# A change to a kernel

A Trainium2 kernel in raw Bass. Each change is traced through the code before it is run; then its result is given, and at the end why.

## The inputs

From the reference program:

~~~python
kernel_name = 'mk_adj_preln_d1_adj_r2_3eb7bd'
_drawn_inputs = setup_inputs
def setup_inputs(seed: int=0):
    np.random.seed(seed)
    _w = jnp.asarray
    def _rec_inputs():
        import jax
        import jax.numpy as jnp
        _gk = jax.random.key(seed)
        x = -0.0002928 + 1 * jax.random.normal(jax.random.fold_in(_gk, 1), (4096, 256), jnp.float32)
        _w = (1.0 + jnp.arange(4096, dtype=jnp.float32)) ** (-0.5)
        _w = _w / _w.mean()
        _pij = jnp.clip(0.000976562 * _w[:, None] * _w[None, :], 0.0, 1.0)
        _a = jax.random.uniform(jax.random.fold_in(_gk, 2), (4096, 4096)) < _pij
        adj = _a.astype(jnp.int32)
        return (x, adj)
    x, adj = _rec_inputs()
    def _L0_gnn_setup():
        import jax, jax.numpy as jnp
        import numpy as np
        N, D_IN, D_OUT = (4096, 256, 256)
        key = jax.random.key(seed)
        ks = jax.random.split(key, 8)
        scale_in = 1.0 / np.sqrt(D_IN)
        scale_cat = 1.0 / np.sqrt(2 * D_OUT)
        return {'x': jax.random.normal(ks[0], (N, D_IN), dtype=jnp.float32), 'adj': jax.random.randint(ks[1], (N, N), 0, 2, dtype=jnp.int32), 'W_self': jax.random.uniform(ks[2], (D_IN, D_OUT), jnp.float32, -scale_in, scale_in), 'b_self': jax.random.uniform(ks[3], (D_OUT,), jnp.float32, -scale_in, scale_in), 'W_nb': jax.random.uniform(ks[4], (D_IN, D_OUT), jnp.float32, -scale_in, scale_in), 'b_nb': jax.random.uniform(ks[5], (D_OUT,), jnp.float32, -scale_in, scale_in), 'W_comb': jax.random.uniform(ks[6], (2 * D_OUT, D_OUT), jnp.float32, -scale_cat, scale_cat), 'b_comb': jax.random.uniform(ks[7], (D_OUT,), jnp.float32, -scale_cat, scale_cat)}
    _L0_gnn_all = _L0_gnn_setup()
    _L0_gnn_in = {k: v for k, v in _L0_gnn_all.items() if k in ('W_self', 'b_self', 'W_nb', 'b_nb', 'W_comb', 'b_comb')}
    del _L0_gnn_all
    return {'x': x, 'adj': adj, 'L0_gnn_W_self': _L0_gnn_in['W_self'], 'L0_gnn_b_self': _L0_gnn_in['b_self'], 'L0_gnn_W_nb': _L0_gnn_in['W_nb'], 'L0_gnn_b_nb': _L0_gnn_in['b_nb'], 'L0_gnn_W_comb': _L0_gnn_in['W_comb'], 'L0_gnn_b_comb': _L0_gnn_in['b_comb']}
def setup_inputs(seed=0):
    import zlib
    import numpy as np
    out = dict(_drawn_inputs(seed))
    spreads = {}
    factors = {'L0_gnn_b_self': 5.977, 'L0_gnn_b_nb': 5.284, 'L0_gnn_b_comb': 3.14}
    for name, (base, spread) in spreads.items():
        noise = np.random.default_rng([zlib.crc32(name.encode()), seed]).standard_normal(out[name].shape)
        drawn = base * np.exp(spread * noise) if base else spread * noise
        out[name] = jnp.asarray(drawn.astype(out[name].dtype))
    for name, factor in factors.items():
        out[name] = (out[name] * factor).astype(out[name].dtype)
    return out
~~~

## The kernel

This version passes the check below.

~~~python
from contextlib import ExitStack
import concourse.bass as bass
from concourse import mybir
ALU = mybir.AluOpType
ACT = mybir.ActivationFunctionType
F32 = mybir.dt.float32
F16 = mybir.dt.float16
I32 = mybir.dt.int32
P = 128
EPS = 1e-5
LIMIT = 1024.0
MAGNITUDE = 0x7FFFFFFF
EXPONENT = 0x7F800000
INVERSE = 254 << 23
TINY = 1e-30
GROUP = 4
BODY = 8
MASKS = 4
RAWS = 2 * MASKS
Z_BANKS = 4
WARM_UP = 10
def gnn_kernel(nc, x, adj_t, w_self_t, w_nb_t, w_comb, b_hidden, b_comb, out):
    N, D = x.shape
    T = N // P
    KC = D // P
    HALF = T * P // 2
    DW = D + 1
    PITCH = D + 8
    x_dram = x.rearrange("(p t) d -> p t d", p=P)
    out_dram = out.rearrange("(p t) d -> p t d", p=P)
    with ExitStack() as ctx:
        def sb(name, shape, dt):
            return ctx.enter_context(nc.sbuf_tensor(name, shape, dt))
        def psum(name, shape, dt):
            return ctx.enter_context(nc.psum_tensor(name, shape, dt))
        def sem(name):
            return ctx.enter_context(nc.semaphore(name))
        x_sb = sb("x_sb", [P, T, D], F32)
        s_sb = sb("s_sb", [P, T, D], F32)
        z_hi = sb("z_hi", [P, T, PITCH], F16)
        z_lo = sb("z_lo", [P, T, D], F16)
        raw = sb("raw", [P, RAWS, HALF], I32)
        mask = sb("mask", [P, MASKS, 2 * HALF], F16)
        mask_halves = mask[:, :, :].rearrange("p s (e n) -> p (s e) n", e=2)
        w_fold = sb("w_fold", [P, KC, 2 * D], F32)
        unscale = sb("unscale", [P, D], F32)
        bias = sb("bias", [P, D], F32)
        ident = sb("ident", [P, P], F32)
        ones = sb("ones", [P, P], F32)
        h = sb("h", [P, 2, D], F32)
        h_t = sb("h_t", [P, 2, KC, P], F32)
        moments = sb("moments", [P, GROUP, 6], F32)
        mean_sum = sb("mean_sum", [P, GROUP], F32)
        mean_gap = sb("mean_gap", [P, GROUP], F32)
        square_sum = sb("square_sum", [P, GROUP], F32)
        within = sb("within", [P, GROUP], F32)
        between = sb("between", [P, GROUP], F32)
        var_eps = sb("var_eps", [P, GROUP], F32)
        std = sb("std", [P, GROUP], F32)
        r0 = sb("r0", [P, GROUP], F32)
        newton_a = sb("newton_a", [P, GROUP], F32)
        newton_b = sb("newton_b", [P, GROUP], F32)
        rstd = sb("rstd", [P, 2, GROUP], F32)
        shift = sb("shift", [P, 2, GROUP], F32)
        deg = sb("deg", [P, 1], F32)
        rdeg = sb("rdeg", [P, 1], F32)
        mean_nb = sb("mean_nb", [P, D], F32)
        pre = sb("pre", [P, D], F32)
        b_cols = sb("b_cols", [P, 2 * KC], F32)
        w_stage = mask[:, MASKS - 1, :].bitcast(F32)
        ws_t = w_stage[:, 0:KC * D].rearrange("p (c n) -> p c n", c=KC)
        wn_t = w_stage[:, KC * D:2 * KC * D].rearrange("p (c n) -> p c n", c=KC)
        wc = w_stage[:, 2 * KC * D:4 * KC * D].rearrange("p (c n) -> p c n", c=2 * KC)
        stage2 = mask[:, MASKS - 2, :].bitcast(F32)
        abs_wn = stage2[:, 0:KC * D].rearrange("p (c n) -> p c n", c=KC)
        b_wide = stage2[:, KC * D:KC * D + 2 * KC * P].rearrange("p (c n) -> p c n", c=2 * KC)
        b_comb_bc = stage2[:, 5 * D:6 * D]
        share = stage2[:, 6 * D:7 * D]
        rescale = stage2[:, 7 * D:8 * D]
        acc = [psum(f"acc{i}", [P, 512], F32) for i in range(2)]
        ps_ht = [psum(f"ps_ht{i}", [P, 512], F32) for i in range(2)]
        ps_zs = [psum(f"ps_zs{i}", [P, 512], F32) for i in range(Z_BANKS)]
        ps_wn, ps_ws = ps_zs[0:KC], ps_zs[KC:2 * KC]
        ps_colsum, ps_bias = acc
        x_landed = [sem(f"x_landed{i}") for i in range(2)]
        wn_landed = sem("wn_landed")
        ws_landed = sem("ws_landed")
        biases_landed = sem("biases_landed")
        early_landed = [sem(f"early_landed{i}") for i in range(2)]
        raw_landed = [sem(f"raw_landed{i}") for i in range(RAWS)]
        ident_zero = sem("ident_zero")
        ident_ready = sem("ident_ready")
        degree_ones_ready = sem("degree_ones_ready")
        ones_ready = sem("ones_ready")
        b_wide_ready = sem("b_wide_ready")
        wn_folded = sem("wn_folded")
        ws_folded = sem("ws_folded")
        ws_ready = sem("ws_ready")
        abs_ready = sem("abs_ready")
        colsum_ready = sem("colsum_ready")
        share_ready = sem("share_ready")
        unscale_ready = sem("unscale_ready")
        rescale_ready = sem("rescale_ready")
        bias_summed = sem("bias_summed")
        bias_ready = sem("bias_ready")
        wn_ready = sem("wn_ready")
        moments_ready = sem("moments_ready")
        sums_ready = sem("sums_ready")
        parts_ready = sem("parts_ready")
        var_ready = sem("var_ready")
        std_ready = sem("std_ready")
        r0_ready = sem("r0_ready")
        newton_a_ready = sem("newton_a_ready")
        newton_b_ready = sem("newton_b_ready")
        rstd_ready = sem("rstd_ready")
        shift_ready = sem("shift_ready")
        h_ready = sem("h_ready")
        ht_in_psum = sem("ht_in_psum")
        ht_ready = sem("ht_ready")
        zs_in_psum = sem("zs_in_psum")
        zs_copied = sem("zs_copied")
        zs_taken = sem("zs_taken")
        bias_added = sem("bias_added")
        converted = sem("converted")
        tile_summed = sem("tile_summed")
        deg_ready = sem("deg_ready")
        rdeg_ready = sem("rdeg_ready")
        acc_taken = sem("acc_taken")
        pre_ready = sem("pre_ready")
        out_ready = sem("out_ready")
        stored = sem("stored")
        def row(tensor, t):
            if isinstance(t, int):
                return tensor[:, t, :]
            return tensor[:, bass.ds(t, 1), :].rearrange("p a n -> p (a n)")
        block = ctx.enter_context(nc.Block())
        @block.sync
        def _(sp):
            def load_x(group):
                tiles = slice(group * GROUP, (group + 1) * GROUP)
                sp.dma_start(x_sb[:, tiles, :], x_dram[:, tiles, :]).then_inc(x_landed[group % 2], 16)
            wc_dram = w_comb.rearrange("(c p) n -> p c n", p=P)
            sp.dma_start(wn_t, w_nb_t.rearrange("(c p) n -> p c n", p=P)).then_inc(wn_landed, 16)
            sp.dma_start(wc[:, KC:2 * KC, :], wc_dram[:, KC:2 * KC, :]).then_inc(wn_landed, 16)
            load_x(0)
            sp.dma_start(b_cols[:, :], b_hidden).then_inc(biases_landed, 16)
            sp.dma_start(b_comb_bc, b_comb.broadcast_to([P, D])).then_inc(biases_landed, 16)
            sp.dma_start(ws_t, w_self_t.rearrange("(c p) n -> p c n", p=P)).then_inc(ws_landed, 16)
            sp.dma_start(wc[:, 0:KC, :], wc_dram[:, 0:KC, :]).then_inc(ws_landed, 16)
            load_x(1)
            for group in range(2, T // GROUP):
                sp.wait_ge(x_landed[group % 2], 16 * (group // 2))
                load_x(group)
            for half in range(RAWS):
                if half >= 2:
                    sp.wait_ge(early_landed[half % 2], 16 * (half // 2))
                sp.dma_start(raw[:, half, :], adj_t[half]).then_inc(early_landed[half % 2], 16)
            with sp.Fori(1, T // MASKS) as turn:
                for slot in range(RAWS):
                    sp.wait_ge(converted, turn * RAWS + (slot + 1 - RAWS))
                    sp.dma_start(raw[:, slot, :],
                                 adj_t[bass.ds(turn * RAWS + slot, 1)].rearrange("a p n -> p (a n)")
                                 ).then_inc(raw_landed[slot], 16)
        @block.gpsimd
        def _(pool):
            nc.gpsimd.memset(ident[:], 0.0).then_inc(ident_zero, 1)
            pool.wait_ge(ident_zero, 1)
            nc.gpsimd.affine_select(out=ident[:], in_=ident[:], compare_op=ALU.not_equal, fill=1.0, base=0,
                                    pattern=[[-1, P]], channel_multiplier=1).then_inc(ident_ready, 1)
            nc.gpsimd.memset(z_hi[:, :, D:DW], 1.0).then_inc(degree_ones_ready, 1)
            pool.wait_ge(ones_ready, 1)
            pool.wait_ge(biases_landed, 2 * 16)
            for c in range(2 * KC):
                last = nc.gpsimd.tensor_scalar(b_wide[:, c, :], ones[:], b_cols[:, c:c + 1], None, ALU.mult)
            last.then_inc(b_wide_ready, 1)
            pool.wait_ge(bias_ready, 1)
            def add_bias(t):
                pool.wait_ge(zs_copied, t + 1)
                nc.gpsimd.tensor_tensor(row(s_sb, t), row(s_sb, t), bias[:], ALU.add).then_inc(bias_added, 1)
            with pool.Fori(0, T) as t:
                add_bias(t)
        @block.scalar
        def _(act):
            def normalise(t, k):
                pair, q = k // GROUP, k % GROUP
                nc.scalar.activation(h[:, k % 2, :], row(x_sb, t), ACT.Relu, bias=shift[:, pair, q:q + 1],
                                     scale=rstd[:, pair, q:q + 1]).then_inc(h_ready, 1)
            def take_ht(t, b):
                act.wait_ge(ht_in_psum, t + 1)
                nc.scalar.copy(h_t[:, b].rearrange("p c n -> p (c n)"), ps_ht[b][:, 0:D]).then_inc(ht_ready, 1)
            def copy_zs(t, b):
                act.wait_ge(zs_in_psum, t + 1)
                nc.scalar.copy(row(z_hi, t)[:, 0:D], ps_zs[b][:, 0:D])
                nc.scalar.copy(row(s_sb, t), ps_zs[b][:, D:2 * D]).then_inc(zs_copied, 1)
            def project(turn):
                peeled = isinstance(turn, int)
                for k in range(BODY):
                    t = turn * BODY + k
                    if k % GROUP == 0:
                        group = turn * (BODY // GROUP) + k // GROUP
                        act.wait_ge(var_ready, group + 1)
                        nc.scalar.activation(std[:], var_eps[:], ACT.Sqrt).then_inc(std_ready, 1)
                        act.wait_ge(shift_ready, group + 1)
                    if not peeled or k >= 2:
                        act.wait_ge(ht_in_psum, t - 1)
                    normalise(t, k)
                    if not peeled or k >= 3:
                        act.wait_ge(zs_in_psum, t - 2)
                    if not peeled or k >= 1:
                        take_ht(t - 1, (k - 1) % 2)
                    if peeled and k == 0:
                        act.wait_ge(ws_folded, 1)
                        for c in range(KC):
                            last = nc.scalar.copy(w_fold[:, c, D:2 * D], ps_ws[c][:, 0:D])
                        last.then_inc(ws_ready, 1)
                    if not peeled or k >= 2:
                        copy_zs(t - 2, (k - 2) % Z_BANKS)
            project(0)
            with act.Fori(1, T // BODY) as turn:
                project(turn)
            act.wait_ge(zs_in_psum, T - 2)
            take_ht(T - 1, 1)
            copy_zs(T - 2, (T - 2) % Z_BANKS)
            copy_zs(T - 1, (T - 1) % Z_BANKS)
            with act.Fori(0, T // MASKS - 1) as turn:
                act.wait_ge(out_ready, (turn + 1) * MASKS)
                act.dma_start(out_dram[:, bass.ds(turn * MASKS, MASKS), :],
                              x_sb[:, bass.ds(turn * MASKS, MASKS), :]).then_inc(stored, 16)
            for t in range(T - MASKS, T):
                act.wait_ge(out_ready, t + 1)
                act.dma_start(out_dram[:, t, :], x_sb[:, t, :]).then_inc(stored, 16)
            act.wait_ge(stored, 16 * (T // MASKS - 1 + MASKS))
        @block.vector
        def _(dve):
            def variance(group):
                for q in range(GROUP):
                    last = nc.vector.bn_stats(moments[:, q, :], row(x_sb, group * GROUP + q))
                last.then_inc(moments_ready, 1)
                dve.wait_ge(moments_ready, group + 1)
                nc.vector.tensor_tensor(mean_sum[:], moments[:, :, 1], moments[:, :, 4], ALU.add)
                nc.vector.tensor_tensor(mean_gap[:], moments[:, :, 1], moments[:, :, 4], ALU.subtract)
                nc.vector.tensor_tensor(square_sum[:], moments[:, :, 2], moments[:, :, 5],
                                        ALU.add).then_inc(sums_ready, 1)
                dve.wait_ge(sums_ready, group + 1)
                nc.vector.tensor_scalar(within[:], square_sum[:], 1.0 / D, EPS, ALU.mult, ALU.add)
                nc.vector.scalar_tensor_tensor(out=between[:], in0=mean_gap[:], scalar=0.25, in1=mean_gap[:],
                                               op0=ALU.mult, op1=ALU.mult).then_inc(parts_ready, 1)
                dve.wait_ge(parts_ready, group + 1)
                nc.vector.tensor_tensor(var_eps[:], within[:], between[:], ALU.add).then_inc(var_ready, 1)
            def normaliser(group, pair, peeled):
                dve.wait_ge(std_ready, group + 1)
                nc.vector.reciprocal(r0[:], std[:]).then_inc(r0_ready, 1)
                dve.wait_ge(r0_ready, group + 1)
                nc.vector.tensor_tensor(newton_a[:], var_eps[:], r0[:], ALU.mult).then_inc(newton_a_ready, 1)
                dve.wait_ge(newton_a_ready, group + 1)
                nc.vector.scalar_tensor_tensor(out=newton_b[:], in0=newton_a[:], scalar=-0.5, in1=r0[:],
                                               op0=ALU.mult, op1=ALU.mult).then_inc(newton_b_ready, 1)
                dve.wait_ge(newton_b_ready, group + 1)
                if not peeled:
                    dve.wait_ge(h_ready, (group - 1) * GROUP)
                nc.vector.scalar_tensor_tensor(out=rstd[:, pair, :], in0=newton_b[:], scalar=1.5, in1=r0[:],
                                               op0=ALU.add, op1=ALU.mult).then_inc(rstd_ready, 1)
                dve.wait_ge(rstd_ready, group + 1)
                nc.vector.scalar_tensor_tensor(out=shift[:, pair, :], in0=mean_sum[:], scalar=-0.5,
                                               in1=rstd[:, pair, :], op0=ALU.mult,
                                               op1=ALU.mult).then_inc(shift_ready, 1)
            def low_part(group):
                for q in range(GROUP):
                    t, b = group * GROUP + q, q % Z_BANKS
                    dve.wait_ge(zs_copied, t + 1)
                    nc.vector.tensor_tensor(row(z_lo, t), ps_zs[b][:, 0:D], row(z_hi, t)[:, 0:D],
                                            ALU.subtract).then_inc(zs_taken, 1)
            def to_mask(half):
                nc.vector.tensor_scalar(row(mask_halves, half), row(raw, half), 0, None,
                                        ALU.is_gt).then_inc(converted, 1)
            nc.vector.memset(ones[:], 1.0).then_inc(ones_ready, 1)
            dve.wait_ge(x_landed[0], 16)
            variance(0)
            dve.wait_ge(wn_folded, 1)
            for c in range(KC):
                last = nc.vector.tensor_scalar(abs_wn[:, c, :].bitcast(I32), ps_wn[c][:, 0:D].bitcast(I32),
                                               MAGNITUDE, None, ALU.bitwise_and)
            last.then_inc(abs_ready, 1)
            normaliser(0, 0, True)
            dve.wait_ge(colsum_ready, 1)
            nc.vector.tensor_scalar(share, ps_colsum[:, 0:D], TINY, 1.0 / LIMIT,
                                    ALU.max, ALU.mult).then_inc(share_ready, 1)
            dve.wait_ge(share_ready, 1)
            nc.vector.tensor_scalar(unscale[:].bitcast(I32), share.bitcast(I32), EXPONENT, None,
                                    ALU.bitwise_and).then_inc(unscale_ready, 1)
            dve.wait_ge(unscale_ready, 1)
            nc.vector.tensor_scalar(rescale.bitcast(I32), unscale[:].bitcast(I32), -1.0, float(INVERSE),
                                    ALU.mult, ALU.add).then_inc(rescale_ready, 1)
            dve.wait_ge(rescale_ready, 1)
            for c in range(KC):
                last = nc.vector.tensor_tensor(w_fold[:, c, 0:D], ps_wn[c][:, 0:D], rescale, ALU.mult)
            last.then_inc(wn_ready, 1)
            dve.wait_ge(bias_summed, 1)
            nc.vector.tensor_tensor(bias[:], ps_bias[:, 0:D], b_comb_bc, ALU.add).then_inc(bias_ready, 1)
            dve.wait_ge(x_landed[1], 16)
            variance(1)
            normaliser(1, 1, True)
            low_part(0)
            dve.wait_ge(early_landed[0], 16)
            to_mask(0)
            with dve.Fori(1, T // BODY) as turn:
                dve.wait_ge(x_landed[0], turn * 16 + 16)
                variance(turn * 2)
                normaliser(turn * 2, 0, False)
                dve.wait_ge(early_landed[1], turn * 16)
                to_mask(turn * 2 - 1)
                low_part(turn * 2 - 1)
                dve.wait_ge(x_landed[1], turn * 16 + 16)
                variance(turn * 2 + 1)
                normaliser(turn * 2 + 1, 1, False)
                dve.wait_ge(early_landed[0], turn * 16 + 16)
                to_mask(turn * 2)
                low_part(turn * 2)
            low_part(T // GROUP - 1)
            dve.wait_ge(early_landed[1], 16 * RAWS // 2)
            to_mask(RAWS - 1)
            dve.wait_ge(bias_added, T)
            def finish(t, b):
                dve.wait_ge(tile_summed, t + 1)
                nc.vector.tensor_scalar(deg[:], acc[b][:, D:DW], 1.0, None, ALU.max).then_inc(deg_ready, 1)
                dve.wait_ge(deg_ready, t + 1)
                nc.vector.reciprocal(rdeg[:], deg[:]).then_inc(rdeg_ready, 1)
                dve.wait_ge(rdeg_ready, t + 1)
                nc.vector.scalar_tensor_tensor(out=mean_nb[:], in0=acc[b][:, 0:D], scalar=rdeg[:], in1=unscale[:],
                                               op0=ALU.mult, op1=ALU.mult).then_inc(acc_taken, 1)
                dve.wait_ge(acc_taken, t + 1)
                nc.vector.tensor_tensor(pre[:], mean_nb[:], row(s_sb, t), ALU.add).then_inc(pre_ready, 1)
                dve.wait_ge(pre_ready, t + 1)
                nc.vector.scalar_tensor_tensor(out=row(x_sb, t), in0=pre[:], scalar=0.0, in1=row(x_sb, t),
                                               op0=ALU.max, op1=ALU.add).then_inc(out_ready, 1)
            with dve.Fori(0, T // MASKS - 1) as turn:
                for k in range(MASKS):
                    finish(turn * MASKS + k, k % 2)
                    for slot in (2 * k, 2 * k + 1):
                        dve.wait_ge(raw_landed[slot], turn * 16 + 16)
                        to_mask(slot)
            for k in range(MASKS):
                finish(T - MASKS + k, k % 2)
        @block.tensor
        def _(pe):
            pe.wait_ge(ones_ready, 1)
            for _ in range(WARM_UP):
                nc.tensor.matmul(ps_bias[:, 0:P], ones[:], ones[:], start=True, stop=True)
            def fold(w_t, offset, target, c):
                for m in range(KC):
                    last = nc.tensor.matmul(target[c][:, 0:D], w_t[:, m, c * P:(c + 1) * P], wc[:, offset + m, :],
                                            start=(m == 0), stop=(m == KC - 1))
                return last
            pe.wait_ge(wn_landed, 2 * 16)
            for c in range(KC):
                last = fold(wn_t, KC, ps_wn, c)
            last.then_inc(wn_folded, 1)
            pe.wait_ge(ws_landed, 2 * 16)
            fold(ws_t, 0, ps_ws, 0)
            pe.wait_ge(abs_ready, 1)
            for c in range(KC):
                last = nc.tensor.matmul(ps_colsum[:, 0:D], ones[:], abs_wn[:, c, :],
                                        start=(c == 0), stop=(c == KC - 1))
            last.then_inc(colsum_ready, 1)
            fold(ws_t, 0, ps_ws, 1).then_inc(ws_folded, 1)
            pe.wait_ge(b_wide_ready, 1)
            for c in range(2 * KC):
                last = nc.tensor.matmul(ps_bias[:, 0:D], b_wide[:, c, :], wc[:, c, :],
                                        start=(c == 0), stop=(c == 2 * KC - 1))
            last.then_inc(bias_summed, 1)
            pe.wait_ge(ident_ready, 1)
            def transpose_h(t, b):
                pe.wait_ge(h_ready, t + 1)
                for c in range(KC):
                    last = nc.tensor.transpose(ps_ht[b][:, c * P:(c + 1) * P], h[:, b, c * P:(c + 1) * P], ident[:])
                last.then_inc(ht_in_psum, 1)
            def products(t, b, bank):
                pe.wait_ge(ht_ready, t + 1)
                for c in range(KC):
                    last = nc.tensor.matmul(ps_zs[bank][:, :], h_t[:, b, c, :], w_fold[:, c, :],
                                            start=(c == 0), stop=(c == KC - 1))
                last.then_inc(zs_in_psum, 1)
            def project(turn):
                peeled = isinstance(turn, int)
                for k in range(BODY):
                    t = turn * BODY + k
                    if not peeled or k >= 2:
                        pe.wait_ge(ht_ready, t - 1)
                    transpose_h(t, k % 2)
                    if peeled and k == 1:
                        pe.wait_ge(wn_ready, 1)
                        pe.wait_ge(ws_ready, 1)
                    if not peeled or k > Z_BANKS:
                        pe.wait_ge(zs_taken, t - Z_BANKS)
                    if not peeled or k >= 1:
                        products(t - 1, (k - 1) % 2, (k - 1) % Z_BANKS)
            project(0)
            with pe.Fori(1, T // BODY) as turn:
                project(turn)
            pe.wait_ge(zs_taken, T - Z_BANKS)
            products(T - 1, 1, (T - 1) % Z_BANKS)
            pe.wait_ge(degree_ones_ready, 1)
            def sum_tile(t, k):
                peeled = isinstance(t, int)
                b = k % 2
                if not peeled or k >= 2:
                    pe.wait_ge(acc_taken, t - 1)
                for j in range(T):
                    if j % (T // 2) == 0:
                        pe.wait_ge(converted, t * 2 + (1 + j // (T // 2)))
                    if peeled and k == 0 and j >= T - GROUP:
                        pe.wait_ge(zs_taken, j + 1)
                    m = mask[:, k, j * P:(j + 1) * P]
                    if j < T - 1:
                        nc.tensor.matmul(acc[b][:, 0:DW], m, z_hi[:, j, 0:DW], start=(j == 0), stop=False)
                        nc.tensor.matmul(acc[b][:, 0:D], m, z_lo[:, j, :], start=False, stop=False)
                    else:
                        nc.tensor.matmul(acc[b][:, 0:D], m, z_lo[:, j, :], start=False, stop=False)
                        nc.tensor.matmul(acc[b][:, 0:DW], m, z_hi[:, j, 0:DW], start=False,
                                         stop=True).then_inc(tile_summed, 1)
            for k in range(MASKS):
                sum_tile(k, k)
            with pe.Fori(1, T // MASKS) as turn:
                for k in range(MASKS):
                    sum_tile(turn * MASKS + k, k)
def kernel(x, adj, L0_gnn_W_self, L0_gnn_b_self, L0_gnn_W_nb, L0_gnn_b_nb, L0_gnn_W_comb, L0_gnn_b_comb):
    import numpy as np
    import concourse.bacc as bacc
    from concourse.bass_utils import run_bass_kernel_spmd
    x, adj = np.asarray(x), np.asarray(adj)
    N, D = x.shape
    T, KC = N // P, D // P
    adj_t = adj.reshape(P, T, P, 2, T // 2).transpose(1, 3, 2, 4, 0).reshape(2 * T, P, N // 2)
    columns = [np.asarray(b).reshape(KC, P).T for b in (L0_gnn_b_self, L0_gnn_b_nb)]
    arrays = {
        "x": x,
        "adj_t": adj_t,
        "w_self_t": np.asarray(L0_gnn_W_self).T,
        "w_nb_t": np.asarray(L0_gnn_W_nb).T,
        "w_comb": np.asarray(L0_gnn_W_comb),
        "b_hidden": np.concatenate(columns, axis=1),
        "b_comb": np.asarray(L0_gnn_b_comb).reshape(1, D),
    }
    arrays = {name: np.ascontiguousarray(a) for name, a in arrays.items()}
    nc = bacc.Bacc("TRN2", target_bir_lowering=False, num_devices=1)
    ins = [nc.dram_tensor(name, a.shape, mybir.dt.from_np(a.dtype), kind="ExternalInput").ap()
           for name, a in arrays.items()]
    out = nc.dram_tensor("out", (N, D), F32, kind="ExternalOutput").ap()
    gnn_kernel(nc, *ins, out)
    return run_bass_kernel_spmd(nc, [arrays], core_ids=[0]).results[0]["out"]
~~~

## The check

Each version is built for the chip and then run in the instruction-level simulator with its race detector on. The run must end, and the outputs must be finite and agree with the reference within bounds. A version can fail by a data race, a semaphore race, a deadlock, NaN or inf, wrong values, a read of memory that it has not written, or a refusal by the build. The simulator fills memory that was never written with NaN and refuses most reads of bytes that still belong to an earlier tile. The race detector takes semaphore waits and drains, with what follows from them, as order. Queue order serves between TensorE's matmuls and transposes, except in the row-tile case below; on another engine it does not order a compute instruction's write after an earlier compute instruction's read, whatever the distance. It also counts as data races, when nothing orders them, two engines on one PSUM bank and 32-partition quadrant, reads included; two matmuls from different row tiles of one tiling mode into one bank and quadrant; and two Pool instructions in which different Q7 cores both read or both write the same 16 partitions, the cores being counted from each operand's start partition. A wait on an engine's compute instruction covers its earlier compute instructions. Most reads of SBUF or PSUM bytes last written under another tensor's name are refused, padding included.

## Change 1, to the kernel above

~~~diff
--- before.py
+++ after.py
@@ -15,6 +15,7 @@
 TINY = 1e-30
 GROUP = 4
 BODY = 8
+LEVELS = 5
 MASKS = 4
 RAWS = 2 * MASKS
 Z_BANKS = 4
@@ -24,8 +25,6 @@
     T = N // P
     KC = D // P
     HALF = T * P // 2
-    DW = D + 1
-    PITCH = D + 8
     x_dram = x.rearrange("(p t) d -> p t d", p=P)
     out_dram = out.rearrange("(p t) d -> p t d", p=P)
     with ExitStack() as ctx:
@@ -37,8 +36,7 @@
             return ctx.enter_context(nc.semaphore(name))
         x_sb = sb("x_sb", [P, T, D], F32)
         s_sb = sb("s_sb", [P, T, D], F32)
-        z_hi = sb("z_hi", [P, T, PITCH], F16)
-        z_lo = sb("z_lo", [P, T, D], F16)
+        z = sb("z", [P, T, 2 * D], F16)
         raw = sb("raw", [P, RAWS, HALF], I32)
         mask = sb("mask", [P, MASKS, 2 * HALF], F16)
         mask_halves = mask[:, :, :].rearrange("p s (e n) -> p (s e) n", e=2)
@@ -47,8 +45,12 @@
         bias = sb("bias", [P, D], F32)
         ident = sb("ident", [P, P], F32)
         ones = sb("ones", [P, P], F32)
-        h = sb("h", [P, 2, D], F32)
-        h_t = sb("h_t", [P, 2, KC, P], F32)
+        ones_column = sb("ones_column", [P, 1], F16)
+        h_space = sb("h_space", [P, 4, D], F32)
+        h = h_space[:, 0:2, :]
+        h_t = h_space[:, 2:4, :].rearrange("p b (c n) -> p b c n", c=KC)
+        block_sums = h_space[:, :, :].rearrange("p b n -> p (b n)").bitcast(F16)
+        counts = sb("counts", [P, 2, P], F16)
         moments = sb("moments", [P, GROUP, 6], F32)
         mean_sum = sb("mean_sum", [P, GROUP], F32)
         mean_gap = sb("mean_gap", [P, GROUP], F32)
@@ -64,7 +66,8 @@
         shift = sb("shift", [P, 2, GROUP], F32)
         deg = sb("deg", [P, 1], F32)
         rdeg = sb("rdeg", [P, 1], F32)
-        mean_nb = sb("mean_nb", [P, D], F32)
+        low_sum = sb("low_sum", [P, D], F32)
+        whole_sum = sb("whole_sum", [P, D], F32)
         pre = sb("pre", [P, D], F32)
         b_cols = sb("b_cols", [P, 2 * KC], F32)
         w_stage = mask[:, MASKS - 1, :].bitcast(F32)
@@ -82,6 +85,7 @@
         ps_zs = [psum(f"ps_zs{i}", [P, 512], F32) for i in range(Z_BANKS)]
         ps_wn, ps_ws = ps_zs[0:KC], ps_zs[KC:2 * KC]
         ps_colsum, ps_bias = acc
+        ps_deg = ps_ht
         x_landed = [sem(f"x_landed{i}") for i in range(2)]
         wn_landed = sem("wn_landed")
         ws_landed = sem("ws_landed")
@@ -90,7 +94,6 @@
         raw_landed = [sem(f"raw_landed{i}") for i in range(RAWS)]
         ident_zero = sem("ident_zero")
         ident_ready = sem("ident_ready")
-        degree_ones_ready = sem("degree_ones_ready")
         ones_ready = sem("ones_ready")
         b_wide_ready = sem("b_wide_ready")
         wn_folded = sem("wn_folded")
@@ -123,10 +126,14 @@
         bias_added = sem("bias_added")
         converted = sem("converted")
         tile_summed = sem("tile_summed")
+        counts_step = [sem(f"counts_step{i}") for i in range(LEVELS)]
         deg_ready = sem("deg_ready")
         rdeg_ready = sem("rdeg_ready")
-        acc_taken = sem("acc_taken")
+        low_sum_ready = sem("low_sum_ready")
+        whole_sum_ready = sem("whole_sum_ready")
+        scaled_ready = sem("scaled_ready")
         pre_ready = sem("pre_ready")
+        relu_ready = sem("relu_ready")
         out_ready = sem("out_ready")
         stored = sem("stored")
         def row(tensor, t):
@@ -167,7 +174,6 @@
             pool.wait_ge(ident_zero, 1)
             nc.gpsimd.affine_select(out=ident[:], in_=ident[:], compare_op=ALU.not_equal, fill=1.0, base=0,
                                     pattern=[[-1, P]], channel_multiplier=1).then_inc(ident_ready, 1)
-            nc.gpsimd.memset(z_hi[:, :, D:DW], 1.0).then_inc(degree_ones_ready, 1)
             pool.wait_ge(ones_ready, 1)
             pool.wait_ge(biases_landed, 2 * 16)
             for c in range(2 * KC):
@@ -179,6 +185,12 @@
                 nc.gpsimd.tensor_tensor(row(s_sb, t), row(s_sb, t), bias[:], ALU.add).then_inc(bias_added, 1)
             with pool.Fori(0, T) as t:
                 add_bias(t)
+            pool.wait_ge(bias_added, T)
+            with pool.Fori(0, T) as t:
+                pool.wait_ge(scaled_ready, t + 1)
+                nc.gpsimd.tensor_tensor(pre[:], pre[:], row(s_sb, t), ALU.add).then_inc(pre_ready, 1)
+                pool.wait_ge(relu_ready, t + 1)
+                nc.gpsimd.tensor_tensor(row(x_sb, t), row(x_sb, t), pre[:], ALU.add).then_inc(out_ready, 1)
         @block.scalar
         def _(act):
             def normalise(t, k):
@@ -190,43 +202,61 @@
                 nc.scalar.copy(h_t[:, b].rearrange("p c n -> p (c n)"), ps_ht[b][:, 0:D]).then_inc(ht_ready, 1)
             def copy_zs(t, b):
                 act.wait_ge(zs_in_psum, t + 1)
-                nc.scalar.copy(row(z_hi, t)[:, 0:D], ps_zs[b][:, 0:D])
+                nc.scalar.copy(row(z, t)[:, 0:D], ps_zs[b][:, 0:D])
                 nc.scalar.copy(row(s_sb, t), ps_zs[b][:, D:2 * D]).then_inc(zs_copied, 1)
-            def project(turn):
-                peeled = isinstance(turn, int)
-                for k in range(BODY):
-                    t = turn * BODY + k
-                    if k % GROUP == 0:
-                        group = turn * (BODY // GROUP) + k // GROUP
-                        act.wait_ge(var_ready, group + 1)
-                        nc.scalar.activation(std[:], var_eps[:], ACT.Sqrt).then_inc(std_ready, 1)
-                        act.wait_ge(shift_ready, group + 1)
-                    if not peeled or k >= 2:
-                        act.wait_ge(ht_in_psum, t - 1)
-                    normalise(t, k)
-                    if not peeled or k >= 3:
-                        act.wait_ge(zs_in_psum, t - 2)
-                    if not peeled or k >= 1:
-                        take_ht(t - 1, (k - 1) % 2)
-                    if peeled and k == 0:
-                        act.wait_ge(ws_folded, 1)
-                        for c in range(KC):
-                            last = nc.scalar.copy(w_fold[:, c, D:2 * D], ps_ws[c][:, 0:D])
-                        last.then_inc(ws_ready, 1)
-                    if not peeled or k >= 2:
-                        copy_zs(t - 2, (k - 2) % Z_BANKS)
-            project(0)
+            def deviation(group):
+                act.wait_ge(var_ready, group + 1)
+                nc.scalar.activation(std[:], var_eps[:], ACT.Sqrt).then_inc(std_ready, 1)
+            def step(t, k):
+                first = T if not isinstance(t, int) else t
+                if k % GROUP == 0:
+                    act.wait_ge(shift_ready, t + GROUP)
+                if first >= 2:
+                    act.wait_ge(ht_in_psum, t - 1)
+                normalise(t, k)
+                if first >= 3:
+                    act.wait_ge(zs_in_psum, t - 2)
+                if first >= 1:
+                    take_ht(t - 1, (k - 1) % 2)
+                if first >= 2:
+                    copy_zs(t - 2, (k - 2) % Z_BANKS)
+            deviation(0)
+            step(0, 0)
+            act.wait_ge(ws_folded, 1)
+            for c in range(KC):
+                last = nc.scalar.copy(w_fold[:, c, D:2 * D], ps_ws[c][:, 0:D])
+            last.then_inc(ws_ready, 1)
+            step(1, 1)
+            step(2, 2)
+            deviation(1)
+            for t in range(3, BODY - 1):
+                step(t, t)
             with act.Fori(1, T // BODY) as turn:
-                project(turn)
+                deviation(turn * 2)
+                step(turn * BODY - 1, BODY - 1)
+                for k in range(0, 3):
+                    step(turn * BODY + k, k)
+                deviation(turn * 2 + 1)
+                for k in range(3, BODY - 1):
+                    step(turn * BODY + k, k)
+            step(T - 1, BODY - 1)
             act.wait_ge(zs_in_psum, T - 2)
             take_ht(T - 1, 1)
             copy_zs(T - 2, (T - 2) % Z_BANKS)
             copy_zs(T - 1, (T - 1) % Z_BANKS)
+            def finish(t, b):
+                act.wait_ge(tile_summed, t + 1)
+                nc.scalar.copy(low_sum[:], acc[b][:, D:2 * D]).then_inc(low_sum_ready, 1)
+                act.wait_ge(pre_ready, t + 1)
+                nc.scalar.activation(pre[:], pre[:], ACT.Relu).then_inc(relu_ready, 1)
             with act.Fori(0, T // MASKS - 1) as turn:
+                for k in range(MASKS):
+                    finish(turn * MASKS + k, k % 2)
                 act.wait_ge(out_ready, (turn + 1) * MASKS)
                 act.dma_start(out_dram[:, bass.ds(turn * MASKS, MASKS), :],
                               x_sb[:, bass.ds(turn * MASKS, MASKS), :]).then_inc(stored, 16)
             for t in range(T - MASKS, T):
+                finish(t, t % 2)
                 act.wait_ge(out_ready, t + 1)
                 act.dma_start(out_dram[:, t, :], x_sb[:, t, :]).then_inc(stored, 16)
             act.wait_ge(stored, 16 * (T // MASKS - 1 + MASKS))
@@ -263,16 +293,15 @@
                 dve.wait_ge(rstd_ready, group + 1)
                 nc.vector.scalar_tensor_tensor(out=shift[:, pair, :], in0=mean_sum[:], scalar=-0.5,
                                                in1=rstd[:, pair, :], op0=ALU.mult,
-                                               op1=ALU.mult).then_inc(shift_ready, 1)
-            def low_part(group):
-                for q in range(GROUP):
-                    t, b = group * GROUP + q, q % Z_BANKS
-                    dve.wait_ge(zs_copied, t + 1)
-                    nc.vector.tensor_tensor(row(z_lo, t), ps_zs[b][:, 0:D], row(z_hi, t)[:, 0:D],
-                                            ALU.subtract).then_inc(zs_taken, 1)
+                                               op1=ALU.mult).then_inc(shift_ready, GROUP)
+            def low_part(t, b):
+                dve.wait_ge(zs_copied, t + 1)
+                nc.vector.tensor_tensor(row(z, t)[:, D:2 * D], ps_zs[b][:, 0:D], row(z, t)[:, 0:D],
+                                        ALU.subtract).then_inc(zs_taken, 1)
             def to_mask(half):
                 nc.vector.tensor_scalar(row(mask_halves, half), row(raw, half), 0, None,
                                         ALU.is_gt).then_inc(converted, 1)
+            nc.vector.memset(ones_column[:], 1.0)
             nc.vector.memset(ones[:], 1.0).then_inc(ones_ready, 1)
             dve.wait_ge(x_landed[0], 16)
             variance(0)
@@ -300,7 +329,8 @@
             dve.wait_ge(x_landed[1], 16)
             variance(1)
             normaliser(1, 1, True)
-            low_part(0)
+            for t in range(0, GROUP - 1):
+                low_part(t, t % Z_BANKS)
             dve.wait_ge(early_landed[0], 16)
             to_mask(0)
             with dve.Fori(1, T // BODY) as turn:
@@ -309,38 +339,57 @@
                 normaliser(turn * 2, 0, False)
                 dve.wait_ge(early_landed[1], turn * 16)
                 to_mask(turn * 2 - 1)
-                low_part(turn * 2 - 1)
+                for t in range(-GROUP - 1, -1):
+                    low_part(turn * BODY + t, t % Z_BANKS)
                 dve.wait_ge(x_landed[1], turn * 16 + 16)
                 variance(turn * 2 + 1)
                 normaliser(turn * 2 + 1, 1, False)
                 dve.wait_ge(early_landed[0], turn * 16 + 16)
                 to_mask(turn * 2)
-                low_part(turn * 2)
-            low_part(T // GROUP - 1)
+                for t in range(-1, GROUP - 1):
+                    low_part(turn * BODY + t, t % Z_BANKS)
+            for t in range(T - GROUP - 1, T):
+                low_part(t, t % Z_BANKS)
             dve.wait_ge(early_landed[1], 16 * RAWS // 2)
             to_mask(RAWS - 1)
-            dve.wait_ge(bias_added, T)
+            def count(t, k):
+                for level in range(LEVELS):
+                    width = HALF >> level
+                    if level == 0:
+                        left, right = mask[:, k, 0:HALF], mask[:, k, HALF:2 * HALF]
+                    else:
+                        dve.wait_ge(counts_step[level - 1], t + 1)
+                        left, right = block_sums[:, 0:width], block_sums[:, width:2 * width]
+                    target = block_sums[:, 0:width] if level < LEVELS - 1 else counts[:, k % 2, :]
+                    nc.vector.tensor_tensor(target, left, right, ALU.add).then_inc(counts_step[level], 1)
             def finish(t, b):
                 dve.wait_ge(tile_summed, t + 1)
-                nc.vector.tensor_scalar(deg[:], acc[b][:, D:DW], 1.0, None, ALU.max).then_inc(deg_ready, 1)
+                nc.vector.tensor_scalar(deg[:], ps_deg[b][:, 0:1], 1.0, None, ALU.max).then_inc(deg_ready, 1)
+                dve.wait_ge(low_sum_ready, t + 1)
+                nc.vector.tensor_tensor(whole_sum[:], acc[b][:, 0:D], low_sum[:], ALU.add).then_inc(whole_sum_ready, 1)
                 dve.wait_ge(deg_ready, t + 1)
                 nc.vector.reciprocal(rdeg[:], deg[:]).then_inc(rdeg_ready, 1)
                 dve.wait_ge(rdeg_ready, t + 1)
-                nc.vector.scalar_tensor_tensor(out=mean_nb[:], in0=acc[b][:, 0:D], scalar=rdeg[:], in1=unscale[:],
-                                               op0=ALU.mult, op1=ALU.mult).then_inc(acc_taken, 1)
-                dve.wait_ge(acc_taken, t + 1)
-                nc.vector.tensor_tensor(pre[:], mean_nb[:], row(s_sb, t), ALU.add).then_inc(pre_ready, 1)
-                dve.wait_ge(pre_ready, t + 1)
-                nc.vector.scalar_tensor_tensor(out=row(x_sb, t), in0=pre[:], scalar=0.0, in1=row(x_sb, t),
-                                               op0=ALU.max, op1=ALU.add).then_inc(out_ready, 1)
-            with dve.Fori(0, T // MASKS - 1) as turn:
+                dve.wait_ge(whole_sum_ready, t + 1)
+                if not isinstance(t, int) or t > 0:
+                    dve.wait_ge(out_ready, t)
+                nc.vector.scalar_tensor_tensor(out=pre[:], in0=whole_sum[:], scalar=rdeg[:], in1=unscale[:],
+                                               op0=ALU.mult, op1=ALU.mult).then_inc(scaled_ready, 1)
+            def replace(turn, k):
+                for slot in (2 * k, 2 * k + 1):
+                    dve.wait_ge(raw_landed[slot], turn * 16 + 16)
+                    to_mask(slot)
+            def main_turn(turn, last):
                 for k in range(MASKS):
-                    finish(turn * MASKS + k, k % 2)
-                    for slot in (2 * k, 2 * k + 1):
-                        dve.wait_ge(raw_landed[slot], turn * 16 + 16)
-                        to_mask(slot)
-            for k in range(MASKS):
-                finish(T - MASKS + k, k % 2)
+                    t = turn * MASKS + k
+                    count(t, k)
+                    finish(t, k % 2)
+                    if not last:
+                        replace(turn, k)
+            main_turn(0, False)
+            with dve.Fori(1, T // MASKS - 1) as turn:
+                main_turn(turn, False)
+            main_turn(T // MASKS - 1, True)
         @block.tensor
         def _(pe):
             pe.wait_ge(ones_ready, 1)
@@ -399,25 +448,21 @@
                 project(turn)
             pe.wait_ge(zs_taken, T - Z_BANKS)
             products(T - 1, 1, (T - 1) % Z_BANKS)
-            pe.wait_ge(degree_ones_ready, 1)
             def sum_tile(t, k):
                 peeled = isinstance(t, int)
                 b = k % 2
                 if not peeled or k >= 2:
-                    pe.wait_ge(acc_taken, t - 1)
+                    pe.wait_ge(scaled_ready, t - 1)
                 for j in range(T):
                     if j % (T // 2) == 0:
                         pe.wait_ge(converted, t * 2 + (1 + j // (T // 2)))
-                    if peeled and k == 0 and j >= T - GROUP:
+                    if peeled and k == 0 and j >= T - GROUP - 1:
                         pe.wait_ge(zs_taken, j + 1)
-                    m = mask[:, k, j * P:(j + 1) * P]
-                    if j < T - 1:
-                        nc.tensor.matmul(acc[b][:, 0:DW], m, z_hi[:, j, 0:DW], start=(j == 0), stop=False)
-                        nc.tensor.matmul(acc[b][:, 0:D], m, z_lo[:, j, :], start=False, stop=False)
-                    else:
-                        nc.tensor.matmul(acc[b][:, 0:D], m, z_lo[:, j, :], start=False, stop=False)
-                        nc.tensor.matmul(acc[b][:, 0:DW], m, z_hi[:, j, 0:DW], start=False,
-                                         stop=True).then_inc(tile_summed, 1)
+                    last = nc.tensor.matmul(acc[b][:, :], mask[:, k, j * P:(j + 1) * P], z[:, j, :],
+                                            start=(j == 0), stop=(j == T - 1))
+                pe.wait_ge(counts_step[LEVELS - 1], t + 1)
+                nc.tensor.matmul(ps_deg[b][:, 0:1], counts[:, b, :], ones_column[:],
+                                 start=True, stop=True).then_inc(tile_summed, 1)
             for k in range(MASKS):
                 sum_tile(k, k)
             with pe.Fori(1, T // MASKS) as turn:
~~~

### Trace

1. The diff in order, with T=32, D=256, HALF=2048.
 - Constants: `LEVELS = 5` arrives; `DW` and `PITCH` go.
 - SBUF: `z_hi` and `z_lo` become `z` [P,32,512] F16. `h`, `h_t` and `block_sums` are views of `h_space`. `ones_column`, `counts`, `low_sum` and `whole_sum` are new; `mean_nb` goes.
 - PSUM: `ps_deg = ps_ht`.
 - Semaphores: `counts_step[5]`, `low_sum_ready`, `whole_sum_ready`, `scaled_ready`, `relu_ready` in; `acc_taken`, `degree_ones_ready` out.
 - Pool: a finishing loop of two adds on `pre` and `x_sb`.
 - ACT: projection is rotated into `deviation` and `step`; `finish` copies `low_sum` and applies Relu.
 - DVE: `shift_ready` rises by 4; `low_part` lags one tile; `count` and a new `finish` appear.
 - PE: one 512-wide matmul per block, then a degree matmul.

2. Space in bytes: `x_sb`, `s_sb`, `z`, `mask` 4×32768 = 131072; `raw` 65536; `w_fold` 4096; `unscale`, `bias` 2048; `ident`, `ones` 1024; `h_space` 4096; `counts` 512; `low_sum`, `whole_sum`, `pre` 3072; `moments` 96; ten 16-byte tensors 160; `rstd`, `shift` 64; `deg`, `rdeg`, `b_cols`, `ones_column` 26. Sum 211802, against about 208 KiB. Rounding small tensors to 32 bytes adds 262. It fits. PSUM stays at eight banks.

3. Does the rotated projection lose a step? ACT: steps 0..6, then turns 1..3 run `turn*8-1` and k=0..6 (7..14, 15..22, 23..30), then 31. Deviations 0, 1, then 2..7. `low_part`: 0..2; turn 1 gives 3..6 and 7..10; turn 3 gives 19..22 and 23..26; then 27..31. Banks: -5%4 = 3 and 3%4 = 3. All tiles appear once.

4. Does `shift_ready` still count right? `then_inc(shift_ready, GROUP)` gives 4(g+1), and `act.wait_ge(shift_ready, t + GROUP)` at t=4g asks exactly that. The Trainium skill's overview speaks of compute semaphores by 1, the DMA ones by 16; nothing printed shows a builder refusing 4. A small doubt stays.

5. Can the projection deadlock? DVE `normaliser(1)` needs `std_ready` 2, from `deviation(1)` after step 2; step 2 needs `zs_in_psum` 1, from products(0), after `wn_ready`, which DVE has given earlier. `low_part(2)` needs `zs_copied` 3, from step 4, after shift 8: given. `normaliser(2)` needs `deviation(2)`, after step 6, which needs products(4) behind `zs_taken` 1: met. `low_part(6)` needs copy 6 in step 8, shift 12 given, products(6) behind `zs_taken` 3, met by tiles 0..2. `deviation(3)` follows step 10, whose copy 8 needs products(8) behind `zs_taken` 5: tiles 3..6 are taken by then. At the end products(31) asks 28, met by `low_part(27)` on copy 27 in step 29. No cycle.

6. Are buffers reused safely there? `normalise` waits `ht_in_psum` t-1, so transposes of t-2 are done with `h`. `take_ht(t-1)` follows `zs_in_psum` t-2, so products(t-3) are done with `h_t`. `normaliser(g)` waits `h_ready` 4(g-1) before overwriting its pair; step 7 reading pair 1 lies before `normaliser(3)`'s wait for 8. `std` for group g+1 is written only after `var_ready` g+2, which follows DVE's read of it.

7. Does `block_sums` overwrite live `h` or `h_t`? The first `count` follows `low_part(31)`, which waits `zs_copied` 32; ACT copied tile 31 after `zs_in_psum` 32, hence after products(31) and every transpose. The tensor name is the same, `h_space`, and level 0 writes all 2048 F16 elements before later levels read.

8. Does `count` compute the degree? Level 0 adds column c and c+2048, blocks j and j+16. Widths 2048, 1024, 512, 256, 128 fold 32 blocks to one, with target `counts[:, k % 2, :]`. Values up to 32 are exact in F16. In-place levels put output exactly on the left input, element for element. The matmul with `ones_column` sums partitions into [P,1]. `ones_column` is set before `ones`, whose `ones_ready` PE awaits, so it is written.

9. Is the level-0 read of `mask` ordered after `to_mask` on the same DVE, which the Trainium skill's Vector page says queue order alone does not give? For t=4, slots 0 and 1 are converted after finish(0); count(1) then waits `counts_step[0]` on a later DVE instruction, covering them. For tile 3, `to_mask(7)` is covered by count(0). For tile 0, `to_mask(0)` and `to_mask(1)` precede many waited variance operations. Replacement waits on `tile_summed` and `counts_step`, so both PE and DVE reads are finished.

10. DVE scratch: count(t+1) level 0 overwrites `block_sums` read by level 4 of t. PE's degree matmul waits `counts_step[4]`, and finish(t) waits `tile_summed`, closing it. `whole_sum`, `deg` and `rdeg` are rewritten in finish(t+1) after count(t+1)'s waits on later DVE work, which cover scaled(t). `counts[b]` is reused two tiles on, after `tile_summed`.

11. PSUM banks: DVE reads `acc[b]` only after `low_sum_ready`, so not beside ACT. PE refills `acc[b]` and `ps_deg[b]` for t after `scaled_ready` t-1, meaning tile t-2, which covers the degree read and, through `low_sum_ready`, ACT's. `ps_ht` was released by `ht_ready` 32 before products(31). The 512-column output is one full bank; the degree's `start=True` lies in another bank.

12. `pre` goes DVE, Pool, ACT, Pool by `scaled_ready`, `pre_ready`, `relu_ready`, `out_ready`; the next DVE write waits `out_ready` t. `low_sum` for t+1 is written after ACT's `pre_ready` t+1, later than `whole_sum`. Pool operands all lie in SBUF at partition 0, and `bias_added` T guards `s_sb`.

13. Progress in the main phase: finish(0) needs `tile_summed` 1, which needs `counts_step[4]` 1, issued before it, and `converted` 2. sum_tile(4) asks `converted` 9 and 10 from replace(0,0) after finish(0). Turns 0..6 replace, turn 7 does not. The first `sum_tile` reads z 0..26 under `zs_taken` 28 from products(31), and waits for the rest.

14. Values: hi and lo sums are added in F32, scaled, then `s`, Relu and `x`: the same formula. The riskiest access is `block_sums` over `h_t`, closed by `dve.wait_ge(zs_copied, t + 1)` at t=31. The forecast is a pass, with small doubt on the increment of 4.

Verdict before the run: it passes the check (chance of passing: 88 in 100).

### Result

The version passed the check.

## Why change 1 passed

A near version failed with a data race:

~~~text
RaceCondition: Single-core race (core 0)
READ(s_sb) without proper synchronization with prior op WRITE(s_sb) which is Pool instruction #12, but this READ is only synchronized with Pool instructions through #11.
Prior Instruction I-193 :  PL TensorTensor out=[dt.float32@s_sb_set:R[Pool_tmp_198][[8192, 128], [1, 256]]] in=[dt.float32@s_sb_set:R[Pool_tmp_198][[8192, 128], [1, 256]], dt.float32@bias_set:[[256, 128], [1, 256]]] op=AluOpType.add  update:S[bias_added]++1
[cut]
~~~

From that version to this one:

~~~diff
--- before.py
+++ after.py
@@ -186,4 +186,5 @@
             with pool.Fori(0, T) as t:
                 add_bias(t)
+            pool.wait_ge(bias_added, T)
             with pool.Fori(0, T) as t:
                 pool.wait_ge(scaled_ready, t + 1)
~~~

The place where the near version breaks is the handover of `s_sb` inside Pool. `add_bias` writes every row of `s_sb`, and the new finishing loop on the same engine reads the rows back in `nc.gpsimd.tensor_tensor(pre[:], pre[:], row(s_sb, t), ALU.add)`. The change removed `dve.wait_ge(bias_added, T)` from DVE, where it had protected the old `pre` addition. The new `pool.wait_ge(bias_added, T)` takes its place: all 32 increments must arrive before the loop reads anything.

The near version differs only by lacking that line. Its message names the earlier write, I-193, a Pool `TensorTensor` on `s_sb` that updates `bias_added`, and says the read is synchronised with Pool only through #11 while the write is #12. The reader is cut off, but besides `add_bias`, which is the same in the run that passed, only the `pre` addition reads `s_sb`, so it is the reader. `pool.wait_ge(scaled_ready, t + 1)` does not help the read at t=0, because DVE no longer waits on `bias_added`; from t=1 on, `dve.wait_ge(out_ready, t)` already covers the earlier Pool work.

The deciding rule, from the message, is that Pool queue order alone does not order this read after the write. The Trainium skill's GPSIMD page warns of reads from partitions that a different core wrote; both operands here start at partition 0, so each core reads its own rows. The page states no hazard for that case, so harm on a chip is not shown.

The trace in hindsight. The forecast was right. Step 12 decided it: "`bias_added` T guards `s_sb`" names the line whose removal fails, though in one clause and without saying that the old DVE wait had gone. Step 14 ranked `block_sums` over `h_t` as riskiest; its closing line is sound, but the near run broke at `s_sb`. Recounted: 211802 bytes, `shift_ready` at 4(g+1), `converted` 9 and 10 for tile 4. The pass settles step 4's doubt about incrementing by 4 for this build and simulator only.

To carry over. When a consumer moves to the engine that produced its data and the old engine's wait is deleted, check that a wait or an explicit drain on the new engine, or what follows from them, still orders the read after the write. For the race detector, Pool queue order between a write and a later read is not enough.
